# A change to a kernel

A Trainium2 kernel in Tile for eight cores. Each change is traced through the code before it is run; then its result is given, and at the end why.

## The inputs

From the reference program:

~~~python
kernel_name = 'mk_adj_resnorm_d1_adj_r2_11efc2'
_drawn_inputs = setup_float32
def setup_float32(seed: int=0):
    np.random.seed(seed)
    _w = jnp.asarray
    def _rec_inputs():
        import jax
        import jax.numpy as jnp
        _gk = jax.random.key(0)
        x = -0.0005207 + 1.001 * jax.random.normal(jax.random.fold_in(_gk, 1), (4096, 256), jnp.float32)
        _w = (1.0 + jnp.arange(4096, dtype=jnp.float32)) ** (-0.5)
        _w = _w / _w.mean()
        _pij = jnp.clip(0.00195312 * _w[:, None] * _w[None, :], 0.0, 1.0)
        _a = jax.random.uniform(jax.random.fold_in(_gk, 2), (4096, 4096)) < _pij
        _af = _a.astype(jnp.float32)
        adj = _af
        return (x, adj)
    x, adj = _rec_inputs()
    def _L0_gnn_setup():
        import jax, jax.numpy as jnp
        import numpy as np
        N = 2048
        INPUT_DIM = 256
        KEY_DIM = 64
        OUT_DIM = 256
        N_HEADS = 8
        def _xavier_normal(key, shape, gain):
            fan_in, fan_out = (shape[-2], shape[-1])
            std = gain * (2.0 / (fan_in + fan_out)) ** 0.5
            return jax.random.normal(key, shape, dtype=jnp.float32) * std
        key = jax.random.key(0)
        kx, ka, kk, kq, kv, ko = jax.random.split(key, 6)
        gain = 2.0 ** 0.5
        node_matrix = jax.random.normal(kx, (N, INPUT_DIM), dtype=jnp.float32)
        adjacency_matrix = jax.random.randint(ka, (N, N), 0, 2).astype(jnp.float32)
        Wks = _xavier_normal(kk, (N_HEADS, INPUT_DIM, KEY_DIM), gain)
        Wqs = _xavier_normal(kq, (N_HEADS, INPUT_DIM, KEY_DIM), gain)
        Wvs = _xavier_normal(kv, (N_HEADS, INPUT_DIM, KEY_DIM), gain)
        Wo = _xavier_normal(ko, (N_HEADS, KEY_DIM, OUT_DIM), gain)
        return {'node_matrix': node_matrix, 'adjacency_matrix': adjacency_matrix, 'Wks': Wks, 'Wqs': Wqs, 'Wvs': Wvs, 'Wo': Wo}
    _L0_gnn_all = _L0_gnn_setup()
    _L0_gnn_in = {k: v for k, v in _L0_gnn_all.items() if k in ('Wks', 'Wqs', 'Wvs', 'Wo')}
    del _L0_gnn_all
    return {'x': x, 'adj': adj, 'L0_gnn_Wks': _L0_gnn_in['Wks'], 'L0_gnn_Wqs': _L0_gnn_in['Wqs'], 'L0_gnn_Wvs': _L0_gnn_in['Wvs'], 'L0_gnn_Wo': _L0_gnn_in['Wo']}
def setup_float32(seed=0):
    import zlib
    import numpy as np
    out = dict(_drawn_inputs(seed))
    spreads = {}
    factors = {}
    for name, (base, spread) in spreads.items():
        noise = np.random.default_rng([zlib.crc32(name.encode()), seed]).standard_normal(out[name].shape)
        drawn = base * np.exp(spread * noise) if base else spread * noise
        out[name] = jnp.asarray(drawn.astype(out[name].dtype))
    for name, factor in factors.items():
        out[name] = (out[name] * factor).astype(out[name].dtype)
    return out
def setup_inputs():
    return {k: jnp.asarray(v).astype(jnp.bfloat16) for k, v in setup_float32(0).items()}
~~~

## The kernel

This version passes the check below.

~~~python
import ml_dtypes
import numpy as np
import concourse.bass as bass
from concourse import mybir
dt = mybir.dt
ALU = mybir.AluOpType
ACTF = mybir.ActivationFunctionType
AX = mybir.AxisListType
BF, F32, I32, U32 = dt.bfloat16, dt.float32, dt.int32, dt.uint32
BIG = 1.0e16
BLOCKS = ((0, 512, 48), (512, 1024, 40), (1536, 1024, 32), (2560, 1024, 24), (3584, 512, 16))
NCAND = sum(b[2] for b in BLOCKS)
TAKE = (11, 9, 6, 6, 0)
NEAR = (30, 24, 20, 18, 12)
NNEAR = sum(NEAR) - 32
PARTS = ((1, 0, 128), (2, 0, 128), (3, 0, 128), (0, 32, 128), (0, 0, 32))
NREST = NCAND - 32
def input_shard_spec():
    return {}
def groups_of_rows():
    deg = np.minimum(256.0 / np.sqrt(1.0 + 8.0 * np.arange(512)), 256.0) + 1.0
    tot, cnt = np.zeros(32), np.zeros((32, 4), int)
    g, k = np.zeros(512, int), np.zeros(512, int)
    for n in range(512):
        free = [l for l in range(32) if cnt[l, n % 4] < 4]
        l = min(free, key=lambda i: (tot[i] + (16 - cnt[i].sum()) * 5.0, i))
        g[n], k[n] = l, cnt[l].sum()
        cnt[l, n % 4] += 1
        tot[l] += deg[n]
    return g, k
def constants():
    bf = ml_dtypes.bfloat16
    g, k = groups_of_rows()
    n = np.arange(512)
    ind = np.zeros((128, 4, 32), np.float32)
    ind[n % 128, n // 128, g] = 2.0 ** (k + 8)
    p = np.arange(128)
    sel = np.zeros((128, 4, 2, 8, 16), np.float32)
    for t in range(4):
        for lq in range(8):
            for kk in range(16):
                sel[p % 32 == 8 * t + lq, t, kk // 8, lq, kk] = 1
    msk = np.zeros((128, 4, 32), np.float32)
    msk[p, p // 32, :] = 1
    rep = np.zeros((128, 8, 8, 16), np.float32)
    for h in range(8):
        rep[p, p // 16, h, p % 16] = -BIG
    ident = np.eye(128, dtype=np.float32)
    bits = np.zeros((128, NCAND + 33), np.int32)
    o = 0
    om = NCAND + 1
    for (start, _, cap), take in zip(BLOCKS, TAKE):
        bits[:, o : o + cap] = 0x40000000 | start // 512
        bits[:, om : om + take] = start + 8 * (p // 32)[:, None]
        o, om = o + cap, om + take
    bits[:, :NCAND] |= (p // 32 << 3)[:, None]
    bits[:, NCAND] = 1 << (p % 8)
    q = 16 * g + k
    rows = np.zeros((128, 10, 4), np.int32)
    for core in range(8):
        rows[q % 128, core, q // 128] = 8 * n + core
    for i, (t, lo, hi) in enumerate(PARTS):
        here = (q // 128 == t) & (q % 128 >= lo) & (q % 128 < hi)
        rows[q[here] % 128 - lo, 8 + i // 4, i % 4] = n[here]
    iota = np.arange(256).reshape(1, 256).astype(bf)
    places = np.broadcast_to(2.0 ** (np.arange(16, dtype=np.float32) + 8), (128, 16))
    first = np.concatenate([ind.reshape(128, -1).astype(bf), ident.astype(bf), rows.reshape(128, -1).view(bf)], 1)
    rest = np.concatenate([a.reshape(128, -1) for a in (sel, msk, rep, places)], 1).astype(bf)
    return first, rest, bits, iota
def kernel(tc, ins, outs):
    nc = tc.nc
    x, adj = ins["x"], ins["adj"]
    wk, wq, wv, wo = (ins["L0_gnn_" + n] for n in ("Wks", "Wqs", "Wvs", "Wo"))
    out = outs[0]
    c_first, c_rest, c_bits, c_iota = constants()
    d_first = nc.inline_tensor(c_first, name="c_first")
    d_rest = nc.inline_tensor(c_rest, name="c_rest")
    d_bits = nc.inline_tensor(c_bits, name="c_bits")
    d_iota = nc.inline_tensor(c_iota, name="c_iota")
    adj_n = adj[:, :].rearrange("(u p r) m -> r p u m", u=4, r=8)
    out_n = out[:, :].rearrange("(n r) d -> n (r d)", r=8)
    with tc.sbuf_pool(name="per", bufs=1) as per:
        first = per.tile([128, c_first.shape[1]], BF, name="first")
        rest = per.tile([128, c_rest.shape[1]], BF, name="rest")
        bits = per.tile([128, NCAND + 33], I32, name="bits")
        iota = per.tile([1, 256], BF, name="iota")
        nodes_q = per.tile([128, 4], I32, name="nodes_q")
        ones = per.tile([128, 32], BF, name="ones")
        eps = per.tile([128, 1], F32, name="eps")
        A = [per.tile([128, 4, cols], BF, name=f"A{b}") for b, (_, cols, _) in enumerate(BLOCKS)]
        xq = per.tile([128, 4, 256], BF, name="xq")
        GT = per.tile([128, 2, 32, 128], BF, name="GT")
        YT = per.tile([128, 2, 8, 512], BF, name="YT")
        wq_s = per.tile([128, 2, 8, 64], BF, name="wq_s")
        wk_s = per.tile([128, 2, 8, 64], BF, name="wk_s")
        wv_s = per.tile([128, 2, 8, 64], BF, name="wv_s")
        wo_s = per.tile([128, 4, 256], BF, name="wo_s")
        nc.vector.memset(ones[:], 1.0)
        nc.vector.memset(eps[:], 1e-5)
        nc.scalar.dma_start(out=first[:], in_=d_first[:, :])
        nc.scalar.dma_start(out=iota[:], in_=d_iota[:, :])
        pid = nc.partition_id()
        nc.scalar.preload_act_table_set("natural_log_exp_and_others")
        def block(b):
            start, cols, _ = BLOCKS[b]
            return nc.sync.dma_start(out=A[b][:], in_=adj_n[bass.ds(pid, 1), :, :, start : start + cols])
        for b in range(4):
            last = block(b)
        with tc.issue_after(last.ins):
            last = nc.sync.dma_start(out=bits[:], in_=d_bits[:, :])
        def later_loads():
            nc.gpsimd.memset(A[4][0:1, 0, 0:1], 0.0)
            start, cols, _ = BLOCKS[4]
            loads = [(A[4][:], adj_n[bass.ds(pid, 1), :, :, start : start + cols])]
            def weights(w, ws):
                for c in range(2):
                    loads.append((ws[:, c, :, :], w[:, c * 128 : (c + 1) * 128, :].rearrange("h d k -> d h k")))
            weights(wk, wk_s)
            weights(wq, wq_s)
            loads.append((rest[:], d_rest[:, :]))
            weights(wv, wv_s)
            loads.append((wo_s[:], wo[:, :, :].rearrange("(a b) k o -> (b k) a o", b=2)))
            before = last
            for to, of in loads:
                with tc.issue_after(before.ins):
                    before = nc.sync.dma_start(out=to, in_=of)
        ind = first[:, 0:128].rearrange("p (u l) -> p u l", u=4)
        ident = first[:, 128:256]
        rows_i = first[:, 256:336].bitcast(I32).rearrange("p (r t) -> p r t", t=4)
        sel = rest[:, 0:1024].rearrange("p (t h f) -> p t h f", t=4, h=2)
        msk = rest[:, 1024:1152].rearrange("p (s r) -> p s r", s=4)
        rep = rest[:, 1152:2176].rearrange("p (l f) -> p l f", l=8)
        bit = bits[:, NCAND : NCAND + 1]
        rows = first[:, 320:336].bitcast(U32)
        every = [per.tile([hi - lo, 8, 256], BF, name=f"every{i}") for i, (_, lo, hi) in enumerate(PARTS)]
        flags = per.tile([128, 8, 16], BF, name="flags")
        class Tail:
            def __init__(self, i, sb, pp, tag="e", bufs=1):
                t, lo, hi = PARTS[i]
                self.tag, self.bufs = tag, bufs
                self.i, self.t, self.lo, self.n, self.sb, self.pp = i, t, lo, hi - lo, sb, pp
            def heads(self):
                q = 128 * self.t + self.lo
                self.pz = self.pp.tile([128, 4, 128], F32, name="pz", tag=self.tag, bufs=self.bufs)
                for a in range(4):
                    for b in range(2):
                        for c in range(2):
                            nc.tensor.matmul(self.pz[64 * b : 64 * b + 64, a, 0 : self.n], lhsT=wv_s[:, c, 2 * a + b, :], rhs=YT[:, c, 2 * a + b, q : q + self.n], start=c == 0, stop=c == 1)
            def heads_out(self, copy=nc.scalar.copy):
                self.ZT = self.sb.tile([128, 4, 128], BF, name="ZT", bufs=2)
                copy(self.ZT[:, :, 0 : self.n], self.pz[:, :, 0 : self.n])
            def residual(self):
                self.po = self.pp.tile([128, 256], F32, name="po", tag=self.tag, bufs=self.bufs)[0 : self.n, :]
                nc.tensor.matmul(self.po, lhsT=ident[:, self.lo : self.lo + self.n], rhs=xq[:, self.t, :], start=True, stop=False)
            def outputs(self):
                for a in range(4):
                    nc.tensor.matmul(self.po, lhsT=self.ZT[:, a, 0 : self.n], rhs=wo_s[:, a, :], start=False, stop=a == 3)
            def moments(self):
                st = self.sb.tile([128, 6], F32, name="bst", bufs=2)[0 : self.n, :]
                self.mv = self.sb.tile([128, 2], F32, name="mv", bufs=2)[0 : self.n, :]
                nc.vector.bn_stats(out=st, in_=self.po)
                nc.vector.bn_aggr(out=self.mv, in_=st)
            def root(self):
                self.rs = rs = self.sb.tile([128, 2], F32, name="rs", bufs=2)[0 : self.n, :]
                nc.scalar.activation(rs[:, 0:1], self.mv[:, 1:2], ACTF.Ln, bias=eps[0 : self.n, :])
                nc.scalar.activation(rs[:, 1:2], rs[:, 0:1], ACTF.Exp, scale=-0.5)
            def center(self):
                self.ctr = self.sb.tile([128, 256], F32, name="ctr")[0 : self.n, :]
                nc.vector.tensor_scalar(self.ctr, self.po, self.mv[:, 0:1], None, ALU.subtract)
            def scaled(self):
                self.mine = self.sb.tile([128, 256], BF, name="mine", bufs=5)[0 : self.n, :]
                nc.vector.tensor_scalar(self.mine, self.ctr, self.rs[:, 1:2], None, ALU.mult)
            def norm(self):
                self.mine = self.sb.tile([128, 256], BF, name="mine", bufs=5)[0 : self.n, :]
                nc.vector.tensor_scalar(self.mine, self.po, self.mv[:, 0:1], self.rs[:, 1:2], ALU.subtract, ALU.mult)
        def send(t, cc):
            cc.remote_dma_broadcast_einops(every[t.i][:], t.mine, remote_sem=cc.sems[t.i], repeat="R p f -> S p R f")
            cc.wait_inc(cc.sems[t.i], 16, acquire=[every[t.i][:]])
        stores = []
        def store(t):
            one = nc.gpsimd.indirect_dma_start(
                out=out_n, out_offset=bass.IndirectOffsetOnAxis(ap=rows[0 : t.n, t.i : t.i + 1], axis=0), in_=every[t.i][:].rearrange("p r d -> p (r d)"), in_offset=None
            )
            for other in stores:
                tc.declare_no_dep(one.ins, other, reason="the parts hold different rows")
            stores.append(one.ins)
        group = [list(range(8))]
        with tc.sbuf_pool(name="fast", bufs=1) as fs, tc.psum_pool(name="fastp", bufs=2) as pp:
            with tc.collective(replica_groups=group, shared_outs=[flags[:]] + [e[:] for e in every], sems=6) as cc:
                full = attention(tc, x, pid, A, nodes_q, rows_i, xq, GT, YT, wq_s, wk_s, ind, ident, iota, ones, sel, msk, rep, bit, bits, flags, fs, pp, cc, Tail, send, store, later_loads)
        with tc.If(full > 0):
            dense(tc, x, A, GT, YT, ind, rest[:, 2176:2192], ident)
            with tc.sbuf_pool(name="again", bufs=1) as sb, tc.psum_pool(name="againp", bufs=2) as pp:
                parts = [Tail(i, sb, pp) for i in range(len(PARTS))]
                with tc.collective(replica_groups=group, shared_outs=[e[:] for e in every], sems=len(PARTS)) as cc:
                    for t in parts:
                        for stage in (t.heads, t.heads_out, t.residual, t.outputs, t.moments, t.root, t.norm):
                            stage()
                        send(t, cc)
                stores.clear()
                for t in parts:
                    store(t)
def attention(tc, x, pid, A, nodes_q, rows_i, xq, GT, YT, wq_s, wk_s, ind, ident, iota, ones, sel, msk, rep, bit, bits, flags, fs, pp, cc, Tail, send, store, later_loads):
    nc = tc.nc
    ovf = fs.tile([128, 8], F32, name="ovf")
    idxM = fs.tile([128, 3, 32], U32, name="idxM")
    idxS = fs.tile([128, 16], U32, name="idxS")
    B4 = fs.tile([128, 4, 192], BF, name="B4")
    Bh = [fs.tile([128, 128 * m], BF, name=f"Bh{l}") for l, m in enumerate((4, 2))]
    nc.vector.memset(Bh[0][:, 448:512], 1.0)
    nc.vector.memset(Bh[1][:, 128:192], 1.0)
    cand = fs.tile([128, NCAND], F32, name="cand")
    ki = fs.tile([128, NCAND], I32, name="ki")
    km = fs.tile([128, 32], I32, name="km")
    kr = fs.tile([128, NREST], I32, name="kr")
    Ps = [fs.tile([128, 512], BF, name=f"Pp{i}") for i in range(4)]
    for t in Ps:
        nc.vector.memset(t[:, 192:320], 0.0)
    def self_loops(b):
        start, cols, _ = BLOCKS[b]
        for u in range(4):
            lo, hi = max(start, 1024 * u), min(start + cols, 1024 * u + 1024)
            if lo < hi:
                v = A[b][:, u, lo - start : hi - start].rearrange("p (n r) -> p n r", r=8)[:, :, bass.ds(pid, 1)]
                d = slice((lo - 1024 * u) // 8, (hi - 1024 * u) // 8)
                one = nc.vector.tensor_tensor(out=v, in0=v, in1=ident[:, d].unsqueeze(2), op=ALU.max)
        return one
    for b in range(4):
        looped = self_loops(b)
        if b == 1:
            nc.vector.tensor_copy(out=nodes_q[:].unsqueeze(1), in_=rows_i[:, bass.ds(pid, 1), :])
            for t in range(4):
                gathered = nc.gpsimd.indirect_dma_start(out=xq[:, t, :], out_offset=None, in_=x[:, :], in_offset=bass.IndirectOffsetOnAxis(ap=nodes_q[:, t : t + 1].bitcast(U32), axis=0))
            with tc.issue_after(gathered.ins):
                later_loads()
    srcs, keys, offs = [], [], []
    kim = fs.tile([128, 32], I32, name="kim")
    o = om = near = far = 0
    def key(b):
        start, cols, cap = BLOCKS[b]
        n = cols // 4
        pw = pp.tile([128, 256], F32, name="pw", tag="a")
        av = A[b][:].rearrange("p u (a s e) -> p u s e a", s=4, e=8)
        io = iota[:].rearrange("p (e a) -> p e a", e=8)[:, :, 0 : n // 8]
        for s in range(4):
            nc.tensor.matmul(pw[32 * s : 32 * s + 32, 0:n], lhsT=ones[0:1, :], rhs=io, start=True, stop=False, tile_position=(0, 32 * s))
        for u in range(4):
            for s in range(4):
                keyed = nc.tensor.matmul(pw[32 * s : 32 * s + 32, 0:n], lhsT=ind[:, u, :], rhs=av[:, u, s, :, :], start=False, stop=u == 3, tile_position=(0, 32 * s))
        srcs.append(pw[:, 0:n])
        keys.append(fs.tile([128, n], F32, name=f"key{b}"))
        return keyed
    for b in range(4):
        keyed = key(b)
    for b, (_, _, cap) in enumerate(BLOCKS):
        offs.append((o, om, near, far))
        o, om, near, far = o + cap, om + TAKE[b], near + NEAR[b] - TAKE[b], far + cap - NEAR[b]
    def rounds(b, lo, hi):
        o = offs[b][0]
        for r in range(lo, hi):
            m8 = cand[:, o + 8 * r - 8 : o + 8 * r]
            if r:
                nc.vector.match_replace(out=keys[b][:], in_to_replace=m8, in_values=srcs[b], imm_value=-1.0)
                srcs[b] = keys[b][:]
            nc.vector.max(out=cand[:, o + 8 * r : o + 8 * r + 8], in_=srcs[b])
    def take(b, dst, at, lo, hi, copy):
        o = offs[b][0]
        copy(ki[:, o + lo : o + hi], cand[:, o + lo : o + hi])
        nc.vector.scalar_tensor_tensor(dst[:, at : at + hi - lo], ki[:, o + lo : o + hi], 5, bits[:, o + lo : o + hi], ALU.logical_shift_left, ALU.bitwise_or)
    def close(b, copy):
        rounds(b, -(-TAKE[b] // 8), -(-NEAR[b] // 8))
        take(b, kr, offs[b][2], TAKE[b], NEAR[b], copy)
    for b in range(4):
        rounds(b, 0, -(-TAKE[b] // 8))
        o, om = offs[b][0:2]
        (nc.scalar.copy if b < 3 else nc.vector.tensor_copy)(kim[:, om : om + TAKE[b]], cand[:, o : o + TAKE[b]])
        if b < 2:
            close(b, nc.scalar.copy)
    m1 = fs.tile([128, 32], I32, name="m1")
    m2 = fs.tile([128, 32], I32, name="m2")
    nc.vector.tensor_scalar(m1[:], kim[:], 5, 7, ALU.logical_shift_right, ALU.bitwise_and)
    nc.vector.tensor_scalar(m2[:], kim[:], 31, 5, ALU.bitwise_and, ALU.logical_shift_left)
    nc.vector.tensor_tensor(out=m1[:], in0=m1[:], in1=bits[:, NCAND + 1 :], op=ALU.add)
    nc.vector.tensor_tensor(out=m1[:], in0=m1[:], in1=m2[:], op=ALU.add)
    listed = nc.vector.transpose(out=idxM[:, 0, :], in_=m1[:].bitcast(U32))
    with tc.issue_after(looped.ins):
        close(2, nc.vector.tensor_copy)
    with tc.issue_after(listed.ins):
        self_loops(4)
        close(3, nc.vector.tensor_copy)
    with tc.issue_after(keyed.ins):
        key4 = key(4)
    close(4, nc.vector.tensor_copy)
    for b in range(4):
        o, om = offs[b][0:2]
        nc.vector.scalar_tensor_tensor(km[:, om : om + TAKE[b]], kim[:, om : om + TAKE[b]], 5, bits[:, o : o + TAKE[b]], ALU.logical_shift_left, ALU.bitwise_or)
    kn = fs.tile([128, NNEAR], F32, name="kn")
    sq = fs.tile([128, 32], F32, name="sq")
    sp = fs.tile([32, 64], I32, name="sp")
    krf, spf = kr[:].bitcast(F32), sp[:].bitcast(F32)
    src = krf[:, 0:NNEAR]
    for r in range(4):
        nc.vector.max(out=sq[:, 8 * r : 8 * r + 8], in_=src)
        if r < 3:
            nc.vector.match_replace(out=kn[:], in_to_replace=sq[:, 8 * r : 8 * r + 8], in_values=src, imm_value=0.0)
            src = kn[:]
    c3 = fs.tile([32, 4, 24], F32, name="c3")
    for s in range(4):
        nc.vector.tensor_copy(c3[:, s, :], sq[32 * s : 32 * s + 32, 8:32])
    c3v = c3[:].rearrange("p s r -> p (s r)")
    nc.vector.memset(c3v[0:1, :], 0.0)
    for q in range(4):
        nc.vector.max(out=spf[:, 32 + 8 * q : 40 + 8 * q], in_=c3v)
        nc.vector.tensor_copy(spf[:, 8 * q : 8 * q + 8], sq[32 * q : 32 * q + 32, 0:8])
        nc.vector.match_replace(out=c3v, in_to_replace=spf[:, 32 + 8 * q : 40 + 8 * q], in_values=c3v, imm_value=0.0)
    st = fs.tile([32, 2, 32], U32, name="st")
    nodes(nc, fs, sp[:], 32, 64, "s", st[:])
    stv = st[:].rearrange("p a (x y) -> p a x y", y=2)
    for par in range(2):
        for hi in range(2):
            d = 64 * par + 32 * hi
            spilled = nc.vector.tensor_copy(out=idxS[d : d + 32, :], in_=stv[:, hi, :, par])
    def gather(idx, name, bufs):
        t = fs.tile([128, 256], BF, name=name, bufs=bufs)
        nc.gpsimd.indirect_dma_start(out=t[:], out_offset=None, in_=x[:, :], in_offset=bass.IndirectOffsetOnAxis(ap=idx, axis=0))
        return t
    pairs = [4, 5, 6, 7, 8, 9, 10, 11, 12, 13, 14, 15, 1, 2, 3]
    members = {pr: [2 * pr, 2 * pr + 1] for pr in pairs}
    xm, xs = {}, {}
    def main_rows(prs):
        for pr in prs:
            for l in members[pr]:
                xm[l] = gather(idxM[:, 0, l : l + 1], "xm", 30)
    def spill_rows(prs):
        for pr in prs:
            xs[pr] = gather(idxS[:, pr : pr + 1], "xs", 15)
    class Pair:
        def __init__(self, pr):
            self.pr, self.gs = pr, members[pr]
        def gather(self):
            main_rows([self.pr])
            spill_rows([self.pr])
        def rows(self):
            self.pt = pp.tile([128, 2, 3, 128], BF, name="ptx", tag="a")
            for c in range(2):
                for l in self.gs:
                    nc.tensor.transpose(self.pt[:, c, 2 * (l % 2), :], xm[l][:, c * 128 : c * 128 + 128], ident)
                nc.tensor.transpose(self.pt[:, c, 1, :], xs[self.pr][:, c * 128 : c * 128 + 128], ident)
        def rows_out(self, copy=nc.scalar.copy):
            self.XT = fs.tile([128, 2, 3, 128], BF, name="XT", bufs=4)
            copy(self.XT[:], self.pt[:])
        def scores(self):
            XTv = self.XT[:].rearrange("p c b r -> p c (b r)").rearrange("p c (g r) -> p c g r", g=2)
            self.ps = ps = pp.tile([128, 2, 192], F32, name="ps", tag="b")
            for l in self.gs:
                i = l % 2
                nc.tensor.matmul(ps[:, i, :], lhsT=GT[:, 0, l, :], rhs=XTv[:, 0, i, :], start=True, stop=False)
                m, q = (64, 0) if i else (0, 128)
                nc.tensor.matmul(ps[:, i, m : m + 128], lhsT=rep[:, l % 8, :], rhs=B4[:, l // 8, 0:128], start=False, stop=False, skip_group_check=True)
                nc.tensor.matmul(ps[:, i, q : q + 64], lhsT=rep[:, l % 8, :], rhs=B4[:, l // 8, 128:192], start=False, stop=False, skip_group_check=True)
                nc.tensor.matmul(ps[:, i, :], lhsT=GT[:, 1, l, :], rhs=XTv[:, 1, i, :], start=False, stop=True)
        def top(self):
            self.nm = fs.tile([128, 2], F32, name="nm", bufs=4)
            nc.vector.tensor_reduce(out=self.nm[:], in_=self.ps[:], axis=AX.X, op=ALU.max, negate=True)
        def exps(self):
            self.Pw = Ps[self.pr % 4]
            self.P = [self.Pw[:, 0:192], self.Pw[:, 320:512]]
            self.sm = fs.tile([128, 2], F32, name="sm", bufs=4)
            for l in self.gs:
                i = l % 2
                nc.scalar.activation(self.P[i], self.ps[:, i, :], ACTF.Exp, bias=self.nm[:, i : i + 1], accum_out=self.sm[:, i : i + 1])
        def recip(self):
            nc.vector.reciprocal(self.sm[:], self.sm[:])
        def scale(self, copy=nc.vector.tensor_copy):
            P, sm = self.P, self.sm
            for l in self.gs:
                i = l % 2
                if copy == nc.scalar.copy:
                    nc.scalar.mul(P[i], P[i], sm[:, i : i + 1])
                else:
                    nc.vector.tensor_scalar(P[i], P[i], sm[:, i : i + 1], None, ALU.mult)
        def turn(self):
            self.pt = pp.tile([128, 4, 128], BF, name="ptp", tag="c", bufs=1)
            for i in range(4):
                nc.tensor.transpose(self.pt[:, i, :], self.Pw[:, 128 * i : 128 * i + 128], ident)
        def turn_out(self, copy=nc.vector.tensor_copy):
            self.PT = fs.tile([128, 4, 128], BF, name="PT", bufs=3)
            copy(self.PT[:], self.pt[:])
        def sums(self):
            self.py = pp.tile([128, 2, 2, 128], F32, name="py", tag="d", bufs=2)
            for l in self.gs:
                i = l % 2
                for c in range(2):
                    nc.tensor.matmul(self.py[:, i, c, :], lhsT=xm[l][:, c * 128 : c * 128 + 128], rhs=self.PT[:, 3 * i, :], start=True, stop=False)
                    nc.tensor.matmul(self.py[:, i, c, :], lhsT=xs[self.pr][:, c * 128 : c * 128 + 128], rhs=self.PT[:, 1 + i, :], start=False, stop=True)
        def sums_out(self, copy):
            dst = YT[:, :, :, 32 * self.pr + 16 * 0:32 * self.pr + 32].rearrange("p c h (g k) -> p (c h) g k", k=16)
            src = self.py[:].rearrange("p g c (h k) -> p (c h) g k", k=16)
            copy(dst, src)
    class Heavy:
        def __init__(self, l):
            self.l, self.n, self.B, self.XT = l, (4, 2)[l], Bh[l], [None, None]
            self.half = [None, None]
        def gather(self):
            if not self.l:
                spill_rows([0])
            self.xg = [gather(idxM[:, i, self.l : self.l + 1], f"xg{self.l}{i}", 1) for i in range(self.n - 1)] + [xs[0]]
        def rows(self):
            self.pt = pp.tile([128, 2, 4, 128], BF, name="ptx0", tag="a")
            for c in range(2):
                for i in range(self.n):
                    nc.tensor.transpose(self.pt[:, c, i, :], self.xg[i][:, c * 128 : c * 128 + 128], ident)
        def half_rows(self, copy, c):
            self.half[c] = pp.tile([128, 4, 128], BF, name=f"ptx0{c}", tag="a")
            for i in range(self.n):
                nc.tensor.transpose(self.half[c][:, i, :], self.xg[i][:, c * 128 : c * 128 + 128], ident)
        def rows_out(self, copy, c):
            xt = fs.tile([128, 4, 128], BF, name=f"XT{self.l}{c}", bufs=1)
            copy(xt[:, 0 : self.n, :], self.half[c][:, 0 : self.n, :])
            self.XT[c] = xt
        def all_rows_out(self, copy):
            xt = fs.tile([128, 2, 4, 128], BF, name=f"XT{self.l}", bufs=1)
            copy(xt[:, :, 0 : self.n, :], self.pt[:, :, 0 : self.n, :])
            self.XT = [xt[:, 0], xt[:, 1]]
        def scores(self):
            w = 128 * self.n
            self.pw = pp.tile([128, 512], F32, name="ps0", tag="b")
            self.ps = self.pw[:, 0:w]
            for c in range(2):
                nc.tensor.matmul(self.ps, lhsT=GT[:, c, self.l, :], rhs=self.XT[c][:, 0 : self.n, :], start=c == 0, stop=False)
            nc.tensor.matmul(self.ps, lhsT=rep[:, self.l, :], rhs=self.B[:], start=False, stop=True)
        def top(self):
            self.nm = fs.tile([128, 1], F32, name="nm0", bufs=2)
            nc.vector.tensor_reduce(out=self.nm[:], in_=self.ps, axis=AX.X, op=ALU.max, negate=True)
        def exps(self):
            self.sm = fs.tile([128, 1], F32, name="sm0", bufs=2)
            self.Pw = fs.tile([128, 512], BF, name="P0", bufs=2)
            self.P = self.Pw[:, 0 : 128 * self.n]
            nc.scalar.activation(self.P, self.ps, ACTF.Exp, bias=self.nm[:], accum_out=self.sm[:])
        def recip(self):
            nc.vector.reciprocal(self.sm[:], self.sm[:])
        def scale(self, copy):
            if copy == nc.scalar.copy:
                nc.scalar.mul(self.P, self.P, self.sm[:])
            else:
                nc.vector.tensor_scalar(self.P, self.P, self.sm[:], None, ALU.mult)
        def turn(self):
            self.pt = pp.tile([128, 4, 128], BF, name="ptp0", tag="a")
            for i in range(self.n):
                nc.tensor.transpose(self.pt[:, i, :], self.P[:, 128 * i : 128 * i + 128], ident)
        def turn_out(self, copy):
            self.PT = fs.tile([128, 4, 128], BF, name="PT0", bufs=2)
            copy(self.PT[:, 0 : self.n, :], self.pt[:, 0 : self.n, :])
        def sums(self):
            self.py = pp.tile([128, 2, 128], F32, name="py0", tag="d", bufs=2)
            for c in range(2):
                for i in range(self.n):
                    nc.tensor.matmul(self.py[:, c, :], lhsT=self.xg[i][:, c * 128 : c * 128 + 128], rhs=self.PT[:, i, :], start=i == 0, stop=i == self.n - 1)
        def sums_out(self, copy):
            copy(YT[:, :, :, 16 * self.l : 16 * self.l + 16].rearrange("p c h k -> p (c h) k"), self.py[:].rearrange("p c (h k) -> p (c h) k", k=16))
    with tc.issue_after(spilled.ins):
        pb = pp.tile([128, 4, 128], F32, name="pb", tag="c", bufs=1)
        spread(nc, fs, km[:], 128, 32, sel, msk, pb, "m")
        unset(nc, fs, pb[:], bit, B4[:, :, 0:128], [128, 4, 128], "m")
        pb = pp.tile([128, 4, 64], F32, name="pb2", tag="c", bufs=1)
        spread(nc, fs, sp[:], 32, 64, sel, None, pb, "s")
        masked = unset(nc, fs, pb[:], bit, B4[:, :, 128:192], [128, 4, 64], "s")
    wkT = fs.tile([128, 4, 2, 128], BF, name="wkT")
    xqT = fs.tile([128, 2, 512], BF, name="xqT")
    QT = fs.tile([128, 4, 512], BF, name="QT")
    turn = [0]
    def bank(shape, dtype):
        turn[0] += 1
        return pp.tile(shape, dtype, name="pre", tag="bdbde"[turn[0] % 5], bufs=(2, 2, 2, 2, 1)[turn[0] % 5])
    def queries(t):
        pq = bank([128, 4, 128], F32)
        for a in range(4):
            for c in range(2):
                nc.tensor.matmul(pq[:, a, :], lhsT=wq_s[:, c, 2 * a : 2 * a + 2, :].rearrange("p a b -> p (a b)"), rhs=xqT[:, c, 128 * t : 128 * t + 128], start=c == 0, stop=c == 1)
        nc.scalar.mul(QT[:, :, 128 * t : 128 * t + 128], pq[:], 0.125)
    def g_part(t, i, pg):
        last = g_sums(t, i, pg)
        g_out(t, i, pg)
        return last
    def g_sums(t, i, pg):
        c, odd = i // 2, i % 2
        d = 64 * odd
        for j in range(4):
            last = nc.tensor.matmul(pg[:, j, :], lhsT=wkT[d : d + 64, j, c, :], rhs=QT[d : d + 64, j, 128 * t : 128 * t + 128], start=True, stop=True)
        return last
    def g_out(t, i, pg):
        c, odd = i // 2, i % 2
        nc.scalar.copy(GT[:, c, 8 * t : 8 * t + 8, :].rearrange("p l (j o k) -> p o j l k", o=2, k=16)[:, odd, :, :, :], pg[:].rearrange("p h (l k) -> p h l k", k=16))
    def gs(t):
        for i in range(4):
            last = g_part(t, i, bank([128, 4, 128], F32))
        return last
    with tc.issue_after(keyed.ins):
        for c in range(2):
            pt = bank([128, 4, 128], BF)
            for a in range(4):
                nc.tensor.transpose(pt[:, a, :], wk_s[:, c, 2 * a : 2 * a + 2, :].rearrange("p a b -> p (a b)"), ident)
            nc.scalar.copy(wkT[:, :, c, :], pt[:])
        for c in range(2):
            pt = bank([128, 4, 128], BF)
            for t in range(4):
                nc.tensor.transpose(pt[:, t, :], xq[:, t, 128 * c : 128 * c + 128], ident)
            nc.scalar.copy(xqT[:, c, :], pt[:].rearrange("p t q -> p (t q)"))
    with tc.issue_after(key4.ins):
        queries(1)
        queries(2)
        gs(1)
        queries(0)
        queries(3)
        gs(2)
        ready = gs(3)
    srt = fs.tile([128, 72], I32, name="srt")
    srtf = srt[:].bitcast(F32)
    flag = fs.tile([128, 16], BF, name="flag")
    kw = fs.tile([128, NREST], F32, name="kw")
    lim = float(np.array([0x40000000 | 1 << 13], np.int32).view(np.float32)[0])
    def lists():
        for r in range(3, 6):
            for b in range(3):
                if -(-NEAR[b] // 8) <= r < BLOCKS[b][2] // 8:
                    o = offs[b][0] + 8 * r
                    nc.vector.match_replace(out=keys[b][:], in_to_replace=cand[:, o - 8 : o], in_values=keys[b][:], imm_value=-1.0)
                    yield
                    nc.vector.max(out=cand[:, o : o + 8], in_=keys[b][:])
                    yield
        nc.scalar.copy(ki[:], cand[:])
        yield
        for b in range(5):
            o, to = offs[b][0], NNEAR + offs[b][3]
            lo, hi = NEAR[b], BLOCKS[b][2]
            nc.vector.scalar_tensor_tensor(kr[:, to : to + hi - lo], ki[:, o + lo : o + hi], 5, bits[:, o + lo : o + hi], ALU.logical_shift_left, ALU.bitwise_or)
        yield
        nc.vector.match_replace(out=kw[:], in_to_replace=sq[:, 0:8], in_values=krf, imm_value=0.0)
        yield
        for r in range(9):
            m8 = srtf[:, 8 * r : 8 * r + 8]
            nc.vector.max(out=m8, in_=kw[:])
            yield
            if r < 8:
                nc.vector.match_replace(out=kw[:], in_to_replace=m8, in_values=kw[:], imm_value=0.0)
                yield
        nodes(nc, fs, srt[:, 0:64], 128, 64, "x", idxM[:, 1:3, :])
        yield
    def base_masks():
        for l, o in enumerate((384, 192)):
            nc.scalar.copy(Bh[l][:, 0:128], B4[:, 0, 0:128])
            nc.scalar.copy(Bh[l][:, o : o + 64], B4[:, 0, 128:192])
    def masks():
        ws = []
        for i in range(2):
            w = fs.tile([128, 2, 128], BF, name=f"wx{i}")
            wb = fs.tile([128, 2, 32], I32, name=f"wbx{i}")
            ws.append(w)
            for j in range(2):
                nc.vector.tensor_scalar(wb[:, j, :], srt[:, 32 * i : 32 * i + 32], 13 + 8 * j, 255, ALU.logical_shift_right, ALU.bitwise_and)
            yield
            for j in range(2):
                nc.vector.tensor_tensor(out=w[:, j, :].rearrange("p (s r) -> p s r", s=4), in0=wb[:, j, :].unsqueeze(1).to_broadcast([128, 4, 32]), in1=msk, op=ALU.mult)
            yield
        pb = pp.tile([128, 2, 128], F32, name="pb3", tag="c", bufs=1)
        for i in range(2):
            for j in range(2):
                nc.tensor.matmul(pb[:, i, :], lhsT=sel[:, 0, j, :], rhs=ws[i][:, j, :], start=j == 0, stop=j == 1)
        yield
        ua = fs.tile([128, 2, 128], I32, name="uax")
        nc.scalar.copy(ua[:], pb[:])
        yield
        nc.vector.tensor_scalar(ua[:], ua[:], bit, None, ALU.bitwise_and)
        yield
        nc.vector.tensor_scalar(Bh[0][:, 128:384].rearrange("p (a b) -> p a b", a=2), ua[:], 0.0, None, ALU.is_equal)
        yield
    left = fs.tile([128, 4], F32, name="left")
    def overflow():
        nc.vector.memset(ovf[:], 0.0)
        for b in range(4):
            o = offs[b][0] + BLOCKS[b][2]
            nc.vector.tensor_scalar(ovf[:, b : b + 1], cand[:, o - 1 : o], 256.0, None, ALU.is_ge)
            yield
        nc.vector.match_replace(out=keys[4][:], in_to_replace=cand[:, NCAND - 8 :], in_values=keys[4][:], imm_value=-1.0)
        yield
        nc.vector.tensor_reduce(out=left[:, 1:2], in_=krf[:, NNEAR:], axis=AX.X, op=ALU.max)
        nc.vector.tensor_reduce(out=left[:, 0:1], in_=keys[4][:], axis=AX.X, op=ALU.max)
        yield
        nc.vector.match_replace(out=kn[:], in_to_replace=sq[:, 24:32], in_values=kn[:], imm_value=0.0)
        nc.vector.tensor_reduce(out=left[0:32, 3:4], in_=c3v, axis=AX.X, op=ALU.max)
        yield
        nc.vector.tensor_scalar(ovf[:, 4:5], left[:, 0:1], 256.0, None, ALU.is_ge)
        nc.vector.tensor_reduce(out=left[:, 2:3], in_=kn[:], axis=AX.X, op=ALU.max)
        yield
        nc.vector.tensor_scalar(ovf[0:32, 7:8], left[0:32, 3:4], lim, None, ALU.is_ge)
        nc.vector.tensor_tensor(out=left[:, 1:2], in0=left[:, 1:2], in1=left[:, 2:3], op=ALU.max)
        yield
        nc.vector.tensor_scalar(ovf[:, 5:6], srtf[:, 64:65], lim, None, ALU.is_ge)
        nc.vector.tensor_scalar(ovf[:, 6:7], left[:, 1:2], lim, None, ALU.is_ge)
        yield
        nc.vector.memset(flag[:], 0.0)
        for s in range(4):
            nc.vector.memset(ovf[32 * s : 32 * s + 1, 6:7], 0.0)
        yield
        nc.vector.tensor_reduce(out=flag[:, 0:1], in_=ovf[:], axis=AX.X, op=ALU.max)
        yield
    def background():
        yield from lists()
        yield from masks()
        yield from overflow()
    E = mybir.EngineType
    with tc.manual_schedule(engines={E.PE, E.Activation, E.DVE, E.Pool}):
        items = [Pair(pr) for pr in pairs] + [Heavy(0), Heavy(1)]
        parts = [Tail(i, fs, pp) for i in range(3)] + [Tail(3, fs, pp, "b", 2), Tail(4, fs, pp, "a", 2)]
        behind = background()
        def work(count):
            for _ in range(count):
                next(behind, None)
        main_rows(pairs[0:5])
        spill_rows(pairs[0:5])
        for a in items[5:15]:
            a.gather()
        pg = {}
        stages = dict(T="rows", X="rows_out", S="scores", M="top", E="exps", R="recip", C="scale", U="turn", Q="turn_out", Y="sums", Z="sums_out")
        tail_stages = dict(h="heads", x="residual", o="outputs", z="heads_out", b="moments", r="root", c="center", n="norm")
        order = """
            G4 T0 K4 G5 l1 X0' T1 l2 H0 l3 S0 l4 X1' l5 T2 K5 l6 M0 S1 X2' l7 l8 E0 T4 M1 G6 l9 E1 T3 R0 l10 C0 S2 X4 l11 X3' l12 U0 T5 R1 M2 K6 S3 l13 E2 Q0 C1
            G7 M3 X5' U1 S4 R2 l14 Q1' C2 l15 E3 M4 T6 U2 l16 X6 Y0 E4 R3 l17 S5 Q2 Z0' R4 Y1 C3 K7 l18 Y2 M5 Z1' l19 U3 E5 T7 l20 C4 S6 Q3 Z2' R5 l21 Y3 X7' M6
            U4 l22 Z3' C5 S7 Q4 E6 l23 T8 M7 Y4 X8' l24 R6 U5 l25 C6 h1 Z4' l26 Q5 S8 z1' l27 l28 U6 E7 M8 x1 o1 Q6 E8 T9 R7 C7 Y6 b1 X9' Y5 l29 R8 C8 U7 r1 S9
            l30 Q7' l31 Z6' T10 X10' Y7 M9 n1 s1 t1 U8 Z5' S10 l32 E9 Z7 M10 Q8' h2 R9 l33 E10 T11 C9 z2 X11' U9 Y8 R10 C10 Q9' S11 m1 Z8' m2 U10 M11 x2 o2 Q10'
            T12 E11 b2 m3 X12 Y9 m4 R11 S12 C11 Z9' m5 U11 m6 M12 Q11' T13 m7 Y10 E12 X13 m8 r2 m9 S13 R12 Z10' C12 m10 m11 U12 M13 Y11 Q12' w1 T14 E13 w2 Y12 X14
            Z11' w3 S14 R13 C13 U13 M14 Q13' n2 s2 t2 E14 Y13 w4 w5 Ta15 R14 Tb15 C14 Xa15' h3 w6 Xb15 Z13' w7 f T16 Z12 z3' U14 S15 X16 Q14' Y14 M15 x3 S16 Z14
            E15 o3 M16 R15 h4 b3 v1 E16 C15 R16 z4' x4 U15 C16 r3 o4 Q15 n3 U16 Y15 Q16' b4 Y16 v2 Z15 r4 x5 Z16' h5 n4 v3 z5' o5 b5 c5 r5 n5 s3 s4 t3 s5 t4 t5
        """
        for word in order.split():
            copy = nc.scalar.copy if word[-1] == "'" else nc.vector.tensor_copy
            a, j = word[0], word[1:].strip("'")
            if word == "f":
                work(100)
                cc.remote_dma_broadcast_einops(flags[:], flag[:], remote_sem=cc.sems[5], repeat="R p f -> S p R f")
                cc.wait_inc(cc.sems[5], 16, acquire=[flags[:]])
            elif word == "v1":
                fr = fs.tile([128, 1], BF, name="fr")
                nc.vector.tensor_reduce(out=fr[:], in_=flags[:, :, 0], axis=AX.X, op=ALU.max)
            elif word == "v2":
                pov = pp.tile([1, 1], F32, name="pov", tag="c", bufs=1)
                nc.tensor.matmul(pov[:], lhsT=fr[:], rhs=ones[:, 0:1], start=True, stop=True)
            elif word == "v3":
                ovi = fs.tile([1, 1], I32, name="ovi")
                nc.vector.tensor_copy(out=ovi[:], in_=pov[:])
            elif word == "H0":
                base_masks()
            elif a == "G":
                pg[j] = pp.tile([128, 4, 128], F32, name="pg", tag="e", bufs=1)
                g_sums(0, int(j) - 4, pg[j])
            elif a == "K":
                g_out(0, int(j) - 4, pg[j])
            elif word == "l1":
                with tc.issue_after(masked.ins):
                    work(1)
            elif word == "T0":
                with tc.issue_after(ready.ins):
                    items[0].rows()
            elif a in "lmw":
                work(1)
                if word == "l31":
                    for heavy in items[15:]:
                        heavy.gather()
            elif a == "s":
                send(parts[int(j) - 1], cc)
            elif a == "t":
                store(parts[int(j) - 1])
            elif a == "z":
                parts[int(j) - 1].heads_out(copy)
            elif word == "n5":
                parts[4].scaled()
            elif a in tail_stages:
                getattr(parts[int(j) - 1], tail_stages[a])()
            elif j[0] in "ab":
                (items[15].rows_out if a == "X" else items[15].half_rows)(copy, "ab".index(j[0]))
            elif word.startswith("X16"):
                items[16].all_rows_out(copy)
            elif a in "XQZC":
                getattr(items[int(j)], stages[a])(copy)
            elif a in stages:
                getattr(items[int(j)], stages[a])()
    return nc.values_load(ovi[0:1, 0:1], min_val=0, max_val=128)
def nodes(nc, pool, keys, p, n, tag, dst):
    t1 = pool.tile([p, n], I32, name="t1" + tag)
    t2 = pool.tile([p, n], I32, name="t2" + tag)
    t3 = pool.tile([p, n], I32, name="t3" + tag)
    nc.vector.tensor_scalar(t1[:], keys, 7, 9, ALU.bitwise_and, ALU.logical_shift_left)
    nc.vector.tensor_scalar(t2[:], keys, 10, 7, ALU.logical_shift_right, ALU.bitwise_and)
    nc.vector.scalar_tensor_tensor(t3[:], keys, 0x3F8, t2[:], ALU.bitwise_and, ALU.bitwise_or)
    nc.vector.tensor_tensor(out=t1[:], in0=t1[:], in1=t3[:], op=ALU.add)
    nc.vector.transpose(out=dst.rearrange("p a l -> p (a l)"), in_=t1[:].bitcast(U32))
def spread(nc, pool, keys, p, n, sel, msk, dst, tag, ts=(0, 1, 2, 3)):
    wb = pool.tile([p, 2, n], I32, name="wb" + tag, bufs=2)
    nc.vector.tensor_scalar(wb[:, 0, :], keys, 13, 255, ALU.logical_shift_right, ALU.bitwise_and)
    nc.vector.tensor_scalar(wb[:, 1, :], keys, 21, 255, ALU.logical_shift_right, ALU.bitwise_and)
    if msk is None:
        w = pool.tile([p, 2, n], BF, name="w" + tag)
        nc.vector.tensor_copy(out=w[:], in_=wb[:])
    else:
        w = pool.tile([p, 2, 4 * n], BF, name="w" + tag, bufs=2)
        for i in range(2):
            nc.vector.tensor_tensor(
                out=w[:, i, :].rearrange("p (s r) -> p s r", s=4),
                in0=wb[:, i, :].unsqueeze(1).to_broadcast([p, 4, n]),
                in1=msk,
                op=ALU.mult,
            )
    for j, t in enumerate(ts):
        for i in range(2):
            nc.tensor.matmul(dst[:, j, :], lhsT=sel[0:p, t, i, :], rhs=w[:, i, :], start=i == 0, stop=i == 1)
def unset(nc, pool, src, bit, dst, shape, tag):
    a = pool.tile(shape, I32, name="ua" + tag)
    nc.scalar.copy(a[:], src)
    nc.vector.tensor_scalar(a[:], a[:], bit, None, ALU.bitwise_and)
    return nc.vector.tensor_scalar(dst, a[:], 0.0, None, ALU.is_equal)
def dense(tc, x, A, GT, YT, ind, places, ident):
    nc = tc.nc
    with tc.sbuf_pool(name="dn", bufs=1) as dn, tc.psum_pool(name="dnp", bufs=2) as pp:
        X = dn.tile([128, 32, 256], BF, name="X")
        XT = dn.tile([128, 2, 4096], BF, name="dXT")
        nc.sync.dma_start(out=X[:], in_=x[:, :].rearrange("(c p) d -> p c d", p=128))
        perm = dn.tile([128, 4, 512], BF, name="perm")
        nc.vector.tensor_tensor(
            out=perm[:].rearrange("p u (l k) -> p (u l) k", k=16),
            in0=ind.rearrange("p u l -> p (u l)").unsqueeze(2).to_broadcast([128, 128, 16]),
            in1=places.unsqueeze(1).to_broadcast([128, 128, 16]),
            op=ALU.is_equal,
        )
        for a in A:
            nc.vector.tensor_scalar(a[:], a[:], -1.0, None, ALU.add)
        for half in range(2):
            for b in range(8):
                pt = pp.tile([128, 4, 128], BF, name="dpt")
                for i in range(4):
                    nc.tensor.transpose(pt[:, i, :], X[:, 4 * b + i, half * 128 : half * 128 + 128], ident)
                nc.vector.tensor_copy(out=XT[:, half, 512 * b : 512 * b + 512], in_=pt[:].rearrange("p a b -> p (a b)"))
        S = dn.tile([128, 4096], F32, name="dS")
        P = dn.tile([128, 4096], BF, name="dP")
        PT = dn.tile([128, 32, 128], BF, name="dPT")
        R = dn.tile([128, 4, 8, 16], BF, name="dR")
        mx8 = dn.tile([128, 8], F32, name="mx8")
        nm = dn.tile([128, 1], F32, name="dnm")
        sm = dn.tile([128, 1], F32, name="dsm")
        with tc.For_i(0, 32, 1) as l:
            sl = perm[:].rearrange("p u (l k) -> p u l k", k=16)[:, :, bass.ds(l, 1), :]
            for u in range(4):
                nc.vector.tensor_scalar(R[:, u, :, :], sl[:, u, :, :].to_broadcast([128, 8, 16]), BIG, None, ALU.mult)
            for b in range(8):
                a, o = next((A[i], 512 * b - s) for i, (s, w, _) in enumerate(BLOCKS) if s <= 512 * b < s + w)
                ps = pp.tile([128, 512], F32, name="dps")
                for c in range(2):
                    nc.tensor.matmul(ps[:], lhsT=GT[:, c, bass.ds(l, 1), :].rearrange("p a f -> p (a f)"), rhs=XT[:, c, 512 * b : 512 * b + 512], start=c == 0, stop=False)
                for u in range(4):
                    nc.tensor.matmul(ps[:], lhsT=R[:, u, :, :].rearrange("p h k -> p (h k)"), rhs=a[:, u, o : o + 512], start=False, stop=u == 3)
                nc.scalar.copy(S[:, 512 * b : 512 * b + 512], ps[:])
                nc.vector.reduce_max(out=mx8[:, b : b + 1], in_=ps[:], axis=AX.X)
            nc.vector.tensor_reduce(out=nm[:], in_=mx8[:], axis=AX.X, op=ALU.max, negate=True)
            nc.scalar.activation(P[:], S[:], ACTF.Exp, bias=nm[:], accum_out=sm[:])
            nc.vector.reciprocal(sm[:], sm[:])
            nc.vector.tensor_scalar(P[:], P[:], sm[:], None, ALU.mult)
            for b in range(8):
                pt = pp.tile([128, 4, 128], BF, name="dpt")
                for i in range(4):
                    nc.tensor.transpose(pt[:, i, :], P[:, (4 * b + i) * 128 : (4 * b + i + 1) * 128], ident)
                nc.vector.tensor_copy(out=PT[:, 4 * b : 4 * b + 4, :], in_=pt[:])
            py = pp.tile([128, 2, 128], F32, name="dpy")
            for c in range(2):
                for b in range(32):
                    nc.tensor.matmul(py[:, c, :], lhsT=X[:, b, c * 128 : c * 128 + 128], rhs=PT[:, b, :], start=b == 0, stop=b == 31)
            for c in range(2):
                nc.vector.tensor_copy(
                    out=YT[:, c, :, :].rearrange("p h (l k) -> p h l k", k=16)[:, :, bass.ds(l, 1), :],
                    in_=py[:, c, :].rearrange("p (h l k) -> p h l k", l=1, k=16),
                )
~~~

## The check

Each version is built for the chip and then run in the instruction-level simulator with its race detector on. The run must end, and the outputs must be finite and agree with the reference within bounds. A version can fail by a data race, a semaphore race, a deadlock, NaN or inf, wrong values, a read of memory that it has not written, or a refusal by the build. The simulator fills memory that was never written with NaN and refuses most reads of bytes that still belong to an earlier tile. Tile gives a tile its slot at its first write; tiles of one tag take their slots in the order in which the code first writes them, while other ready work may be reordered; a deadlock over slots is found when the kernel is built.

## Change 1, to the kernel above

~~~diff
--- before.py
+++ after.py
@@ -330,7 +330,8 @@
     def main_rows(prs):
         for pr in prs:
             for l in members[pr]:
-                xm[l] = gather(idxM[:, 0, l : l + 1], "xm", 30)
+                if l not in xm:
+                    xm[l] = gather(idxM[:, 0, l : l + 1], "xm", 30)
     def spill_rows(prs):
         for pr in prs:
             xs[pr] = gather(idxS[:, pr : pr + 1], "xs", 15)
@@ -617,6 +618,7 @@
             for _ in range(count):
                 next(behind, None)
         main_rows(pairs[0:5])
+        xm[members[pairs[5]][0]] = gather(idxM[:, 0, members[pairs[5]][0] : members[pairs[5]][0] + 1], "xm", 30)
         spill_rows(pairs[0:5])
         for a in items[5:15]:
             a.gather()
@@ -624,13 +626,13 @@
         stages = dict(T="rows", X="rows_out", S="scores", M="top", E="exps", R="recip", C="scale", U="turn", Q="turn_out", Y="sums", Z="sums_out")
         tail_stages = dict(h="heads", x="residual", o="outputs", z="heads_out", b="moments", r="root", c="center", n="norm")
         order = """
-            G4 T0 K4 G5 l1 X0' T1 l2 H0 l3 S0 l4 X1' l5 T2 K5 l6 M0 S1 X2' l7 l8 E0 T4 M1 G6 l9 E1 T3 R0 l10 C0 S2 X4 l11 X3' l12 U0 T5 R1 M2 K6 S3 l13 E2 Q0 C1
-            G7 M3 X5' U1 S4 R2 l14 Q1' C2 l15 E3 M4 T6 U2 l16 X6 Y0 E4 R3 l17 S5 Q2 Z0' R4 Y1 C3 K7 l18 Y2 M5 Z1' l19 U3 E5 T7 l20 C4 S6 Q3 Z2' R5 l21 Y3 X7' M6
-            U4 l22 Z3' C5 S7 Q4 E6 l23 T8 M7 Y4 X8' l24 R6 U5 l25 C6 h1 Z4' l26 Q5 S8 z1' l27 l28 U6 E7 M8 x1 o1 Q6 E8 T9 R7 C7 Y6 b1 X9' Y5 l29 R8 C8 U7 r1 S9
-            l30 Q7' l31 Z6' T10 X10' Y7 M9 n1 s1 t1 U8 Z5' S10 l32 E9 Z7 M10 Q8' h2 R9 l33 E10 T11 C9 z2 X11' U9 Y8 R10 C10 Q9' S11 m1 Z8' m2 U10 M11 x2 o2 Q10'
-            T12 E11 b2 m3 X12 Y9 m4 R11 S12 C11 Z9' m5 U11 m6 M12 Q11' T13 m7 Y10 E12 X13 m8 r2 m9 S13 R12 Z10' C12 m10 m11 U12 M13 Y11 Q12' w1 T14 E13 w2 Y12 X14
-            Z11' w3 S14 R13 C13 U13 M14 Q13' n2 s2 t2 E14 Y13 w4 w5 Ta15 R14 Tb15 C14 Xa15' h3 w6 Xb15 Z13' w7 f T16 Z12 z3' U14 S15 X16 Q14' Y14 M15 x3 S16 Z14
-            E15 o3 M16 R15 h4 b3 v1 E16 C15 R16 z4' x4 U15 C16 r3 o4 Q15 n3 U16 Y15 Q16' b4 Y16 v2 Z15 r4 x5 Z16' h5 n4 v3 z5' o5 b5 c5 r5 n5 s3 s4 t3 s5 t4 t5
+            G4 K4 T0 l1 G5 l2 X0' T1 l3 K5 l4 S0 H0 l5 l6 G6 X1' l7 T2 M0 l8 S1 E0 X2 l9 K6 T3 R0 l10 M1 l11 S2 X3' C0 l12 T5 E1 M2 U0 l13 T4 E2 R1 l14 G7 X5 S3
+            X4' l15 C1 S5 R2 Q0' l16 M3 K7 T6 l17 M5 U1 E3 Y0 l18 Q1 X6' l19 S4 C2 E5 l20 U2 R3 M4 Y1 Q2 Z0' S6 l21 E4 C3 T7 l22 M6 U3 Z1' Y2 R5 R4 Q3 E6 C4 Y3
+            l23 Z2' X7 U4 T8 Z3' l24 Q4 S7 l25 X8' R6 C5 Y4 l26 C6' M7 U5 S8 Q5 Z4' l27 E7 U6 l28 T9 M8 h1 l29 X9' R7 Q6 Y5 l30 z1' C7 S9 l31 E8 x1 o1 Z5' R8 U7
+            M9 T10 Q7' C8 Y6 b1 E9 X10 U8 Y7 Q8' R9 l32 S10 C9 r1 Z6' l33 T11 M10 Z7' U9 n1 s1 E10 Y8 X11 h2 Q9' R10 m1 C10 S11 z2' m2 U10 Z8' M11 x2 T12 Q10' o2
+            E11 X12 m3 b2 Y10 m4 R11 S12 C11' m5 m6 Z10' M12 U11 T13 r2 m7 Q11' m8 Y9 m9 E12 m10 m11 Y11 X13 w1 Z11' S13 n2 s2 t1 Z9' R12 w2 C12' M13 T14 h3 E13
+            X14 U12 w3 z3' S14 w4 w5 R13 Q12 x3 C13' o3 w6 M14 b3 v1 E14 U13 Y12 Q13 r3 R14 Ta15 C14 Tb15 Xa15' Y13 w7 f t2 Xb15 Z12' n3 U14 S15 Z13' Q14 T16 M15
+            Y14 X16' E15 Z14 S16 M16 h4 R15 E16 C15 z4' U15 R16 x4 C16' o4 Q15 U16 Y15 Q16 b4 Y16 v2 Z15' Z16' r4 h5 x5 n4 v3 z5' o5 b5 c5 r5 n5 s3 t3 s4 s5 t4 t5
         """
         for word in order.split():
             copy = nc.scalar.copy if word[-1] == "'" else nc.vector.tensor_copy
~~~

### Trace

1. The hunks, in order.
 - `main_rows`: adds `if l not in xm`, touching tag "xm" (30 buffers) and the dict `xm`.
 - Before `spill_rows(pairs[0:5])`: one extra gather for `members[pairs[5]][0]`, which is `l = 18`, reading `idxM[:, 0, 18:19]`.
 - `order`: the whole schedule string is replaced. It touches PSUM tags "a" to "e", SBUF tags XT, nm, sm and PT, the `Ps` buffers, the `background()` steps, the tail stages, and the words `f`, `v1`, `v2`, `v3` around `flags`. Some `C` words gain a prime.

2. Gathers. Is a row tile made twice or missed? `pairs[5]` is 9, so members are 18 and 19. Row 18 is gathered early, and `items[5].gather()` then skips 18 and gathers 19. The total stays 15 × 2 = 30 "xm" tiles in 30 buffers. `idxM[:, 0, :]` is written whole by the transpose `listed`. This closes.

3. Background count. `lists()` yields 5 × 2 times for the extra rounds (b1 and b2 at r=3, b0 and b1 at r=4, b0 at r=5), then 3, then 9 + 8, then 1: 31 steps. The new string has l1 to l31 once each in order, so `nodes(...)` writes `idxM[:, 1:3, :]` at l31, and `heavy.gather()` follows inside that word. Masks take steps 32 to 39 (l32, l33, m1 to m6), and `Bh[0][:, 128:384]` is written at m6, ahead of S15. Overflow takes steps 40 to 51, the last being w7, which writes `flag[:, 0:1]`. Word `f` follows w7, so the sent `flag` is complete.

4. Tag "a", two buffers. First writes run T0 T1 T2 T3 T5 T4 T6 T7. T2 needs X0, T3 needs X1, T5 needs X2, T4 needs X3, T6 needs X5, T7 needs X4; each stands earlier. Late: Tb15 needs X14, T16 needs Xa15, U15 needs Xb15, U16 needs X16, h5 needs Q15, x5 needs Q16. All stand earlier. No cycle.

5. Tag "b", two buffers. Order S0 S1 S2 S3 S5 S4 S6. S2 needs M0 and E0; S5 needs M2 and E2; S4 needs M3 and E3; S6 needs M5 and E5, and E5 stands at l19. Late: S16 needs M14 and E14, h4 needs M15 and E15, x4 needs M16 and E16. All precede.

6. Tags "c", "d", "e". In "c" each U is followed by its Q before the next U. pb3 is written at m3 after Q10' and copied at m4 before U11; `pov` at v2 comes after Q14. In "d", Y10 precedes Y9: Y10 needs Z7, Y9 needs Z8, Y11 needs Z10, Y12 needs Z11; all precede. In "e", G4 K4 G5 K5 G6 K6 G7 K7 alternate, then h1 z1 x1 … n1, h2 … n2, h3 … n3. No cycle.

7. SBUF rings. XT (4): X5 needs S0, X4 needs S1, X6 needs S2. PT (3): Q12 needs Y10, which stands before it. sm (4): E5 needs C0, E4 needs C1, E8 needs C4. `Ps[pr % 4]` is a fixed tile, so text order decides its values: E5 follows U1 (buffer 1), E6 follows U2, E12 (pair 1, buffer 1) follows U9, E14 follows U11. These hold.

8. Tail inputs. h1 follows Z0 to Z3. h2 follows Z4 to Z7. h3 follows Z8 to Z11, with Z9' just ahead of it. h4 follows Z12 to Z14. h5 follows Z15 and Z16. The `YT` columns are written before they are read.

9. Primed C. C6', C11', C12', C13' and C16' take `nc.scalar.mul(P[i], P[i], sm[:, i : i + 1])`. Is that operand legal? The Trainium skill's ScalarE page lets ACTIVATE take scale as a per-partition `[128,1]` pointer operand, and `sm` is fp32 in SBUF. The reciprocal R precedes each C. The operand is legal.

10. The flag exchange. Word `f` holds the only write to `flags`: the broadcast `remote_dma_broadcast_einops(flags[:], flag[:], ...)` followed by `cc.wait_inc(cc.sems[5], 16, acquire=[flags[:]])`. Word `v1` reads it: `nc.vector.tensor_reduce(out=fr[:], in_=flags[:, :, 0], ...)`. Does the read still follow the acquire? The old string has `w7 f T16 … b3 v1`. The new one has `w6 M14 b3 v1 E14 U13 Y12 … Y13 w7 f t2`. So `v1` is traced before `f`, and even before w7 computes `flag`.

11. Could anything else fill `flags` or delay `v1`? `flags = per.tile([128, 8, 16], BF, name="flags")` has no memset, and no other line writes it. The words run in text order under `manual_schedule` covering DVE, and the wait on `sems[5]` comes later in the text, so `v1` does not depend on the arrivals. Every core runs the same string, so its own and its peers' flags are sent only after w7 and `f`. At `v1` the tile normally still holds its initial contents, which the simulator fills with NaN.

12. Consequences after the read. `fr` would carry those bytes into the `v2` matmul, then `ovi` and `tc.If(full > 0)`. Separately, a peer running ahead could write `flags` before or during the `v1` read, with no wait between them: a race. The unwritten read does not need a peer running ahead.

13. Weighing. Gathers, slots, rings and tail inputs all close. The fault is `v1` standing ahead of `f`: a read of `flags` before its only writer and its acquire. The read itself is met first, ahead of the NaN it would spread and ahead of the possible race with a peer's write. The forecast is a failure by reading memory never written.

Verdict before the run: it reads memory that it has not written, or goes out of bounds (chance of passing: 3 in 100).

### Result

The version read memory that it had not written, or went out of bounds.

~~~text
concourse.bass_interp.WorkerFailure: Worker process crashed during simulation: 1 (exit code 1), 2 (exit code 1), 3 (exit code 1), 4 (exit code 1), 5 (exit code 1), 6 (exit code 1), 7 (exit code 1), 8 (exit code 1)
Worker 1 raised RuntimeError: Attempt to read data for sbuf tensor flags_138 (id: 30) accessed memory that's uninitialized
(The other workers' errors are in this exception's `raised`, and on stderr.)
~~~

## Trying a fix

Steps 10, 11 and 13 found this. The message's uninitialized `flags_138` is the `flags` tile of step 11, and the read is word `v1`. The id 30 is the tensor's; worker 1 is one of eight alike. The repair moves `v1` behind `f` and its acquire.

~~~diff
--- before.py
+++ after.py
@@ -632,6 +632,6 @@
             M9 T10 Q7' C8 Y6 b1 E9 X10 U8 Y7 Q8' R9 l32 S10 C9 r1 Z6' l33 T11 M10 Z7' U9 n1 s1 E10 Y8 X11 h2 Q9' R10 m1 C10 S11 z2' m2 U10 Z8' M11 x2 T12 Q10' o2
             E11 X12 m3 b2 Y10 m4 R11 S12 C11' m5 m6 Z10' M12 U11 T13 r2 m7 Q11' m8 Y9 m9 E12 m10 m11 Y11 X13 w1 Z11' S13 n2 s2 t1 Z9' R12 w2 C12' M13 T14 h3 E13
-            X14 U12 w3 z3' S14 w4 w5 R13 Q12 x3 C13' o3 w6 M14 b3 v1 E14 U13 Y12 Q13 r3 R14 Ta15 C14 Tb15 Xa15' Y13 w7 f t2 Xb15 Z12' n3 U14 S15 Z13' Q14 T16 M15
-            Y14 X16' E15 Z14 S16 M16 h4 R15 E16 C15 z4' U15 R16 x4 C16' o4 Q15 U16 Y15 Q16 b4 Y16 v2 Z15' Z16' r4 h5 x5 n4 v3 z5' o5 b5 c5 r5 n5 s3 t3 s4 s5 t4 t5
+            X14 U12 w3 z3' S14 w4 w5 R13 Q12 x3 C13' o3 w6 M14 b3 E14 U13 Y12 Q13 r3 R14 Ta15 C14 Tb15 Xa15' Y13 w7 f t2 Xb15 Z12' n3 U14 S15 Z13' Q14 T16 M15
+            Y14 X16' E15 Z14 S16 M16 h4 v1 R15 E16 C15 z4' U15 R16 x4 C16' o4 Q15 U16 Y15 Q16 b4 Y16 v2 Z15' Z16' r4 h5 x5 n4 v3 z5' o5 b5 c5 r5 n5 s3 t3 s4 s5 t4 t5
         """
         for word in order.split():
~~~

With `v1` after `f`, the reduction waits for 16 on `cc.sems[5]`, so all eight cores' flags have landed. `w7` and `f` do not depend on `v1`, so no cycle forms, and `v2` still follows it. No tile or tag changes. Slots of tags "a" to "e", the `Ps` order and the tail inputs recount clean; the remaining risk is a second fault in the reordered schedule that the early crash hid. Chance of passing: 90 in 100.

The patched version passed the check.

The run confirms that `v1` behind `f` passes the check; the patched version was not run on a chip. The patch cures the fault and gives up only the early place of `v1`, now `M16 h4 v1 R15`. The other words keep their relative order, and no other printed word reads `flags`. The try's "one of eight alike" goes beyond the message: eight workers crashed, but only worker 1's error is printed.

## Why change 1 failed

`cc.wait_inc(..., acquire=[flags[:]])` executes nothing itself; it makes this core's later accesses of `flags` wait for the count. A read traced before it does not wait for that count. Before the change the string had `w7 f` well ahead of `v1`, and that order alone protected the reduction.

A chip would be harmed too (not run). Without the wait, `fr` is reduced from whatever bytes lie in `flags`, and `tc.If(full > 0)` is decided by them: cores could skip a needed `dense` pass, or differ on entering a branch that holds a collective.

The trace in hindsight. The forecast was right, with the right cause; steps 10 and 11 decided it. The recounts of 30 row tiles, 31 list steps, and overflow as steps 40 to 51 ending at w7 agree with the code. One detail in step 9 is false: item 16 is a `Heavy`, so C16' runs `nc.scalar.mul(self.P, self.P, self.sm[:])`, not the `Pair` line quoted there; its scale is still a one-column fp32 operand, so the step's conclusion stands. The result settles that nothing else had filled `flags` at that read. The possible second fault of step 12, a peer's push with no wait between it and the `v1` read, was never reached by a run; the patched version lacks it, since its `v1` waits for the full 16.

To carry over. When a schedule written as a string is reordered, check for each received buffer that the word reading it still stands after the word that sends it and calls `wait_inc` with it in `acquire=`, because only later reads wait.
